# A change to a kernel

A Trainium2 kernel in raw Bass. Each change is traced through the code before it is run; then its result is given, and at the end why.

## The inputs

From the reference program:

~~~python
kernel_name = 'mk_xattn_ffn_d4_seqx_r8_631e70'
~~~

The reference program's inputs, by name, type and shape:

~~~text
x: float32 [64, 64, 128]
ctx_1024: float32 [64, 64, 128]
mask_Bx1xSxS2_ff0: float32 [64, 1, 64, 64]
L0_xattn_wq: float32 [128, 128]
L0_xattn_bq: float32 [128]
L0_xattn_wk: float32 [128, 128]
L0_xattn_bk: float32 [128]
L0_xattn_wv: float32 [128, 128]
L0_xattn_bv: float32 [128]
L0_xattn_wo: float32 [128, 128]
L0_xattn_bo: float32 [128]
L0_xattn_time_decay: float32 []
L0_ffn_router_w: float32 [8, 128]
L0_ffn_w1: float32 [8, 128, 512]
L0_ffn_w2: float32 [8, 512, 128]
L1_ffn_gate_w: float32 [8, 128]
L1_ffn_gate_b: float32 [8]
L1_ffn_W1: float32 [8, 128, 512]
L1_ffn_b1: float32 [8, 512]
L1_ffn_W2: float32 [8, 512, 128]
L1_ffn_b2: float32 [8, 128]
L2_xattn_wq: float32 [128, 16, 8]
L2_xattn_wk: float32 [128, 16, 8]
L2_xattn_wv: float32 [128, 16, 8]
L2_xattn_wo: float32 [16, 8, 128]
L2_ffn_weight: float32 [128, 128]
L2_ffn_bias: float32 [128]
L3_xattn_W_qa: float32 [8, 128, 128]
L3_xattn_b_qa: float32 [8, 128]
L3_xattn_W_ka: float32 [8, 128, 128]
L3_xattn_b_ka: float32 [8, 128]
L3_xattn_W_va: float32 [8, 128, 128]
L3_xattn_b_va: float32 [8, 128]
L3_xattn_W_qt: float32 [8, 128, 128]
L3_xattn_b_qt: float32 [8, 128]
L3_xattn_W_kt: float32 [8, 128, 128]
L3_xattn_b_kt: float32 [8, 128]
L3_xattn_W_vt: float32 [8, 128, 128]
L3_xattn_b_vt: float32 [8, 128]
L3_xattn_W_o: float32 [8, 128, 128]
L3_xattn_b_o: float32 [8, 128]
L3_xattn_W_ffn: float32 [8, 128, 128]
L3_xattn_b_ffn: float32 [8, 128]
L3_xattn_gamma: float32 [8, 128]
L3_xattn_beta: float32 [8, 128]
L3_xattn_gating_factor: float32 [8]
L3_ffn_scale: float32 [128]
L3_ffn_centroids: float32 [8, 128]
L3_ffn_up_w: float32 [8, 128, 512]
L3_ffn_down_w: float32 [8, 256, 128]
~~~

## The kernel

This version passes the check below. Parts that the changes do not touch are left out, as marked.

~~~python
from contextlib import ExitStack
import concourse.bass as bass
from concourse import mybir
ALU = mybir.AluOpType
ACT = mybir.ActivationFunctionType
F32 = mybir.dt.float32
AX_X = mybir.AxisListType.X
NT = 32
NP = 16
SMALL = 2.0 ** -40
NBK = 8
NEG = -1000000000.0
MAGIC = 12582912.0
RW = 128
HALF = 14
PARTS = ((0, HALF), (HALF, NT))
SLOTS = [2 * (b - a) + 7 for a, b in PARTS]
NS = sum(SLOTS)
GROUPS = [(c, min(4, end - c)) for start, end in ((0, SLOTS[0]), (SLOTS[0], NS)) for c in range(start, end, 4)]
GA = -(-SLOTS[0] // 4)
NGF = len(GROUPS)
GROUP_OF = {c + j: g for g, (c, n) in enumerate(GROUPS) for j in range(n)}
PARTS1 = ((0, 16), (16, 24), (24, NT))
EARLY = 24
PARTN = 112
RANGE = 3 * PARTN
HALF3 = 16
RW3 = 257
PARTS3 = ((0, HALF3), (HALF3, NT))
SLOTS3 = [b - a + 7 for a, b in PARTS3]
# ... lines 31 to 33 left out
NG3 = len(GROUPS3)
NO3 = 8
GROUP3_OF = {c + j: g for g, (c, n) in enumerate(GROUPS3) for j in range(n)}
SQ = ["L0q", "L0k", "L0v", "L0o", "L2q", "L2k", "L2v", "L2o", "q0", "q0r", "q1", "q1r", "k0", "k0r", "k1", "k1r",
      "va", "vt", "o3", "ffn3"]
# ... lines 39 to 47 stand in the diff
        self.first, total = {}, 0
        for stage, n in counts.items():
            self.first[stage] = total
            total += n
    def at(self, stage, i):
        return self.by * (self.first[stage] + i + 1)
class Eng:
    def __init__(self, e, own):
        self.e, self.own, self.n, self.met, self.prev = e, own, 0, {}, None
    def wait_ge(self, sig, stage, i):
        if i >= 0 and self.met.get(sig.sem.name, 0) < sig.at(stage, i):
            self.met[sig.sem.name] = sig.at(stage, i)
            self.e.wait_ge(sig.sem, sig.at(stage, i))
    def after(self, n):
        if self.met.get(self.own.name, 0) < n:
            self.met[self.own.name] = n
            self.e.wait_ge(self.own, n)
# ... lines 65 to 72 left out
    def raises(self, ins, sig, stage, i):
        ins.then_inc(*sig.up)
        self.prev = (sig.sem, sig.at(stage, i))
    def step(self, f, *a, **k):
        self.after(self.n)
        return self.tick(f(*a, **k))
def build(nc, x, ctx_in, mask, wsq, rows, consts, wq2, w1a, w2a, w1b, w2b, b1, b2, upw, dnw, out):
    with ExitStack() as es:
        def sb(name, shape, dt=F32):
            return es.enter_context(nc.sbuf_tensor(name, shape, dt))
        def psum(name, n):
            return es.enter_context(nc.psum_tensor(name, [128, n], F32))
        def sig(name, by=1, **counts):
            return Sig(es.enter_context(nc.semaphore(name)), by, counts)
        V, S, G, T = nc.vector, nc.scalar, nc.gpsimd, nc.tensor
        rows3 = sb("rows3", [128, NT, RW3])
        XA, X = rows3[:, :, 0:128], rows3[:, :, 128:256]
# ... lines 90 to 96 left out
        K = {"ident": k_ident[:, :]}
        for names, tile_ in ((SMALLS, k_small), (WIDES, k_wide)):
            at = 0
# ... lines 100 to 102 left out
        at = sum(CST[n] for n in SMALLS)
        C = k_small[:, at:at + len(COL)]
        M = k_small[:, at + len(COL):at + len(COL) + 8 * len(SM)].rearrange("p (n e) -> p n e", e=8)
        zero = sb("zero", [128, 8 * RW + 1])
# ... lines 107 to 116 left out
        uni = sb("uni", [128, 12288])
# ... lines 118 to 155 left out
        su = [uni[:, 8192 + 128 * i:8320 + 128 * i] for i in range(9)]
# ... lines 157 to 161 left out
        rt = sb("rt", [128, 3400])
        rts = sb("rts", [128, 64])
        trash = sb("trash", [128, 64])
        gaps, gaps1 = sb("gaps", [128, NT]), sb("gaps1", [128, NT])
# ... lines 166 to 174 stand in the diff
        idxG = sb("idxG", [128, NT, 2], mybir.dt.uint32)
        mvb = [sb(f"mvb{i}", [128, 16]) for i in range(8)]
        gb = [gb2[:, 128 * i:128 * i + 128] for i in range(8)]
        b2r = sb("b2r", [128, 8, 128])
        b0, b1p, b2p = psum("b0", 512), psum("b1", 512), psum("b2", 512)
        bS = psum("bS", 1024)
        bP = psum("bP", 1024)
        b7 = psum("b7", 512)
        HB = [b2p[:, :], bS[:, 0:512], bS[:, 512:1024], b7[:, :]]
        YB = [bP[:, 0:512], bP[:, 512:1024]]
        ident, ones, tri = K["ident"], K["ones"], K["tri"]
# ... lines 186 to 203 left out
        ld_id, ld_wq, ld_small = (sig(n, 16, su=1) for n in ("ld_id", "ld_wq", "ld_small"))
        ld_ctx = [sig(f"ld_ctx{q}", 16, su=1) for q in range(4)]
        ld_wa, ld_rows, ld_rest = sig("ld_wa", 16, su=1), sig("ld_rows", 16, su=1), sig("ld_rest", 16, su=2)
# ... lines 207 to 219 stand in the diff
        s_eo, s_exp, s_zero = sig("s_eo", su=1), sig("s_exp", su=1), sig("s_zero", su=2)
        s_tr, s_cc, s_bv, s_bo = sig("s_tr", su=8), sig("s_cc", su=8), sig("s_bv", su=1), sig("s_bo", su=1)
        s_in, s_sums, s_wc = sig("s_in", su=1), sig("s_sums", su=1), sig("s_wc", su=1)
        tl = {L: NT for L in ("A0", "A1", "A2", "A3")}
        pr = {L: NP for L in ("A0", "A1", "A2", "A3")}
        b_vi = sig("b_vi", A0=3)
        b_cb = sig("b_cb", A1=NP, A2=NP)
        b_ve, b_rs = sig("b_ve", **pr), sig("b_rs", **pr)
        b_xn = sig("b_xn", A0=NP, A1=NP, A3=NP)
# ... lines 229 to 232 left out
        b_OT, b_Oc, b_Y = (sig(n, A0=NP, A2=NP, A3=NP) for n in ("b_OT", "b_Oc", "b_Y"))
        b_xb = sig("b_xb", A0=NP)
# ... lines 235 to 238 left out
        c_xb, c_ks, c_qs, c_Vt, c_Vc, c_y, c_ve2, c_rs2, c_N, c_Nc, c_Z, c_xz = (
            sig(n, A3=NP) for n in ("c_xb", "c_ks", "c_qs", "c_Vt", "c_Vc", "c_y", "c_ve2", "c_rs2", "c_N", "c_Nc", "c_Z", "c_xz"))
        c_K, c_rk, c_Q, c_rq, c_Kx = (sig(n, A3=2 * NP) for n in ("c_K", "c_rk", "c_Q", "c_rq", "c_Kx"))
# ... lines 242 to 253 stand in the diff
        f_dn, f_yo = sig("f_dn", F0=NS, F1=16, F3=NS3), sig("f_yo", F0=NGF, F1=16, F3=NG3)
        q_nm, q_z, q_ab, q_out, q_Y, q_xr = (sig(n, F2=NBK) for n in ("q_nm", "q_z", "q_ab", "q_out", "q_Y", "q_xr"))
        n_fx, n_xs, n_nx = (sig(n, F3=NP) for n in ("n_fx", "n_xs", "n_nx"))
# ... lines 257 to 259 left out
        NEXT = {"A0": "F0", "A1": "F1", "A2": "F2", "A3": "F3"}
        def sp_setup(q):
            q.e.dma_start(ident[:, :], consts["ident"]).then_inc(*ld_id.up)
# ... lines 263 to 268 left out
            q.e.dma_start(k_wide[:, :], consts["wide"]).then_inc(*ld_rest.up)
# ... lines 270 to 272 left out
            for i in range(1, 4):
                q.e.dma_start(X[:, 8 * i:8 * i + 8, :], xv[:, 8 * i:8 * i + 8, :]).then_inc(*ld_x[i].up)
            q.wait_ge(s_zero, "su", 1)
# ... lines 276 to 283 stand in the diff
        def sp_values(q, v):
            q.wait_ge(b_Vc, "A1", v - 4)
            for h in range(2):
# ... lines 287 to 291 left out
        def sp_fetch(q, L, i, c, n):
            ring = ring_of(L, i, n)
            q.wait_ge(f_yo if L == "F3" else f_et, L, i - 4)
            c += 64 * int(L == "F0")
            q.e.dma_start(ring,
                          SP[L][0][128 * c:128 * (c + n), :].rearrange("(c p) d -> p c d", p=128)).then_inc(*fetched[i % 4].up)
        def sp_store(q, L, i, c, n):
            o = uni[:, 9216 + 512 * (i % 2):][:, 0:128 * n]
# ... lines 300 to 319 stand in the diff
                sp_fetch(q, L, g, *GROUPS[g])
            for g in range(3):
                fetch(g)
            for g in range(NGF):
                if g + 3 < NGF:
                    fetch(g + 3)
                sp_store(q, L, g, *GROUPS[g])
        def sp_nearest(q, L):
            def fetch(g):
                h = int(g >= GA3)
                q.wait_ge(scat[h], L, PARTS3[h][1] - PARTS3[h][0] - 1)
                sp_fetch(q, L, g, *GROUPS3[g])
# ... lines 332 to 336 left out
        def sp_program(e):
# ... lines 338 to 345 left out
            sp_weights(q, "F1", w1b, w2b, W2)
            for v in range(4, NP):
# ... lines 348 to 353 stand in the diff
            sp_weights(q, "F3", upw, dnw, W2n)
            sp_nearest(q, "F3")
# ... lines 356 to 360 left out
        def values_of(v):
            return uni[:, 10240 + 512 * (v % 4):10752 + 512 * (v % 4)].rearrange("p (n d) -> p n d", n=4)
        def choices_of(F, t):
            return (1,) if F == "F1" and t < EARLY else (0, 1)
# ... lines 365 to 371 stand in the diff
            return uni[0:PARTN, 7168 + 512 * (i % 2):7552 + 512 * (i % 2)].rearrange("p (c d) -> p c d", c=3)
        def ring_of(L, i, n):
            wide = RW3 if L == "F3" else RW
            return uni[:, 4 * wide * (i % 4):][:, 0:wide * n].rearrange("p (c d) -> p c d", c=n)
        def turned3(g):
            return uni[:, 4112 + 512 * (g % 2):4624 + 512 * (g % 2)]
        def hidden3(c):
            return (uni[:, base + 256 * (c % 3):base + 256 + 256 * (c % 3)] for base in (5136, 5904, 6672))
# ... lines 380 to 384 left out
        def steps_of(B):
            i, j = B % 3, B % 2
            return rt[:, 512 * i:512 * i + 512], uni[:, 8192 + 512 * j:8704 + 512 * j], uni[:, 9216 + 512 * i:9728 + 512 * i]
        def product_of(B):
            return b7[:, :] if B % 2 else bP[:, 512:1024]
        def turned_of(B):
            return rt[:, 2276 + 512 * (B % 2):2788 + 512 * (B % 2)]
        def xT_of(g):
            return uni[:, 8192 + 512 * (g % 2):][:, 0:512]
        def part_of(c):
            return int(c >= SLOTS[0])
# ... lines 396 to 401 stand in the diff
            n = 8 * (PARTS3[h][1] - PARTS3[h][0])
            return b1p[:, 256 * h:256 * h + 2 * n], n
        def ranks_at(h):
            n = 8 * (PARTS[h][1] - PARTS[h][0])
            return (b2p, b7)[h][:, 0:2 * n], n
        def tile(t):
            return 0 <= t < NT
        def pair(v):
            return 0 <= v < NP
# ... lines 411 to 418 left out
        def pe_setup(p):
# ... lines 420 to 424 left out
            T.matmul(bS[:, 128:256], su[6], w_("L0o"), start=True, stop=True).then_inc(*s_bo.up)
            p.wait_ge(s_cc, "su", 1)
        def pe_sums(p):
# ... lines 428 to 433 left out
            T.transpose(bS[:, 640:768], su[5], ident[:, :]).then_inc(*s_sums.up)
        def pe_ranks(p, L, h):
# ... lines 436 to 439 left out
            p.wait_ge(f_oh, L, h)
            T.matmul(o[:, 0:n], ones[:, :], both, start=True, stop=True)
            T.matmul(o[:, n:2 * n], tri[:, :], both, start=True, stop=True).then_inc(*f_rk.up)
        def pe_choices(p, L):
# ... lines 444 to 457 left out
            def down(c):
# ... lines 459 to 461 left out
                p.wait_ge(f_yo, L, g - 2)
# ... lines 463 to 466 left out
            p.wait_ge(b_xr, "A0", NP - 1)
# ... lines 468 to 486 left out
        def pe_pairs(p, L, after):
# ... lines 488 to 540 left out
            def PTr(t):
# ... lines 542 to 544 left out
                if kind == 1:
                    p.wait_ge(f_yo, "F0", NGF - 1)
# ... lines 547 to 563 left out
            def OTr(w):
                p.wait_ge(b_On, L, w)
                p.wait_ge(b_Tc, L, min(w + 3, NP - 1))
# ... lines 567 to 576 left out
            def XT(t):
                p.wait_ge(t_xn, F, t // 2)
                p.wait_ge(b_On, L, min(t // 2 + 2, NP - 1))
                p.wait_ge(t_lc, F, t // 2 - 1)
                T.transpose(b7[:, 288:416], XA[:, t, 0:128], ident[:, :]).then_inc(*t_xT.up)
            def LG(t):
                p.wait_ge(t_xc, F, t)
                T.matmul(b7[:, 416 + 8 * (t % 2):424 + 8 * (t % 2)], xT1[t % 2][:, :], sm(f"r{kind}"), start=True, stop=True).then_inc(*t_lg.up)
# ... lines 585 to 622 left out
        def pe_cross(p, L):
# ... lines 624 to 689 left out
            def OTr(w):
                p.wait_ge(b_On, L, w)
                p.wait_ge(b_Tc, L, min(w + 4, NP - 1))
# ... lines 693 to 702 left out
            def N(w):
                p.wait_ge(c_y, L, w)
                p.wait_ge(c_Vt, L, min(w + 3, NP - 1))
# ... lines 706 to 708 left out
            def Z(w):
                p.wait_ge(c_Nc, L, w)
                p.wait_ge(b_Oc, L, min(w + 1, NP - 1))
# ... lines 712 to 754 left out
        def pe_centre(p, L, t, seen):
# ... lines 756 to 758 left out
            T.transpose(b7[:, 288:416], XA[:, t, :], ident[:, :]).then_inc(*t_xT.up)
        def pe_products(p, L, t):
            p.wait_ge(t_xc, L, t)
            T.matmul(b7[:, 416 + 8 * (t % 2):424 + 8 * (t % 2)], xT1[t % 2][:, :], sm("c3"), start=True, stop=True).then_inc(*t_lg.up)
        def pe_ranks3(p, L, h):
            o, n = ranks3_at(h)
            picks = rt[:, 640:640 + n]
            if h == 0:
                p.wait_ge(c_rq, "A3", 2 * NP - 1)
            p.wait_ge(f_oh, L, h)
            T.matmul(o[:, 0:n], ones[:, :], picks, start=True, stop=True)
            T.matmul(o[:, n:2 * n], tri[:, :], picks, start=True, stop=True).then_inc(*f_rk.up)
        def pe_turn(p, L, i, n):
            ring = ring_of(L, i, n)
            p.wait_ge(fetched[i % 4], L, i // 4)
            p.wait_ge(f_ec, L, i - 1)
            for j in range(n):
                ins = T.transpose(b0[:, 128 * j:128 * j + 128], ring[:, j, 0:128], ident[:, :])
            ins.then_inc(*f_et.up)
        def pe_ranks1(p, L, h):
# ... lines 779 to 790 stand in the diff
                ins.then_inc(*f_et.up)
            def up(i):
                e = i % 8
                xT3 = uni[:, 8192 + 512 * (i % 2):][:, 0:RANGE]
                p.wait_ge(f_ec, L, i)
                p.wait_ge(ld_w[e], L, 1)
                for j in range(4):
# ... lines 798 to 801 left out
                    T.matmul(HB[j][:, 0:RANGE], W1[:, e, 128 * j:128 * j + 128], xT3, start=True, stop=True).then_inc(*f_up.up)
            def down(i):
                e = i % 8
                h = uni[:, 2048 * (i % 2):2048 * (i % 2) + 2048].rearrange("p (c n) -> p c n", c=4)
                p.wait_ge(f_yo, L, i - 2)
                p.wait_ge(f_hA, L, 2 * i + 1)
                p.wait_ge(f_hV, L, 2 * i + 1)
                for j in range(3):
                    for k in range(4):
# ... lines 811 to 817 stand in the diff
            turn(1)
            for i in range(16):
# ... lines 820 to 824 left out
        def pe_qlin(p, L, after):
            p.wait_ge(b_Pc, "A2", NT - 1)
            p.wait_ge(b_Pd, "A2", NT - 1)
            p.wait_ge(b_On, "A2", NP - 1)
# ... lines 829 to 844 left out
        def pe_nearest(p, L):
# ... lines 846 to 852 left out
            def up(c):
# ... lines 854 to 856 left out
                T.matmul(HN[c % 3], xT3[g % 2][:, 128 * (c - GROUPS3[g][0]):][:, 0:128],
                         big1[:, bass.ds(expert[c] * 512, 512)], start=True, stop=True).then_inc(*f_up.up)
            def mid(c):
                p.wait_ge(f_hV, L, c)
                p.wait_ge(n_hcV, L, (c - 2) // 2) if c % 2 == 0 else p.wait_ge(n_hcA, L, (c - 2) // 2)
                if c == 1:
                    p.wait_ge(t_lc, L, NP - 1)
# ... lines 864 to 868 left out
            def down(c):
# ... lines 870 to 872 left out
                p.wait_ge(f_yo, L, g - 2)
# ... lines 874 to 877 left out
            p.wait_ge(c_xz, "A3", NP - 1)
# ... lines 879 to 904 left out
        def pe_program(e):
# ... lines 906 to 911 left out
            pe_pairs(p, "A2", lambda: p.wait_ge(f_yo, "F1", 15))
# ... lines 913 to 926 left out
        def act_pairs(a, L, after):
# ... lines 928 to 995 left out
            def XTc(t):
                a.wait_ge(t_xT, F, t)
                a.wait_ge(t_lg, F, t - 2)
                S.activation(xT1[t % 2][:, :], b7[:, 288:416], ACT.Copy).then_inc(*t_xc.up)
            def FX(w):
# ... lines 1001 to 1004 left out
                ins.then_inc(*t_xn.up)
# ... lines 1006 to 1038 left out
        def act_choices(a, L):
            HB3 = [b2p[:, :], bS[:, 0:512], bS[:, 512:1024]]
            def turn(g):
                c, n = GROUPS[g]
                a.wait_ge(f_et, L, g)
                a.wait_ge(f_up, L, GROUPS[g - 1][0] - 1 if g > 1 else -1)
                S.activation(xT_of(g)[:, 0:128 * n], b0[:, 0:128 * n], ACT.Copy).then_inc(*f_ec.up)
            def weights(c):
# ... lines 1047 to 1051 left out
                S.activation(hT_of(c)[1], big1[:, bass.ds(e * 512, 512)], ACT.Copy).then_inc(*f_wc.up)
            a.wait_ge(b_xr, "A0", NP - 1)
# ... lines 1054 to 1074 left out
        def act_cross(a, L):
# ... lines 1076 to 1107 left out
            def FX(w):
# ... lines 1109 to 1112 left out
                ins.then_inc(*t_xn.up)
# ... lines 1114 to 1147 left out
        def act_centre(a, L, t):
            a.wait_ge(t_xT, L, t)
            a.wait_ge(t_lg, L, t - 2)
            S.activation(xT1[t % 2][:, :], b7[:, 288:416], ACT.Copy).then_inc(*t_xc.up)
        def act_turn(a, L, i, n):
            a.wait_ge(f_et, L, i)
            a.wait_ge(f_up, L, GROUPS3[i - 1][0] - 1 if i > 1 else -1)
            S.activation(turned3(i)[:, 0:128 * n], b0[:, 0:128 * n], ACT.Copy).then_inc(*f_ec.up)
        def act_sparse(a, L):
            def turn(i):
                a.wait_ge(f_et, L, i)
                a.wait_ge(f_up, L, 4 * (i - 2) + 3)
                S.activation(uni[:, 8192 + 512 * (i % 2):][:, 0:RANGE], b0[:, 0:RANGE], ACT.Copy).then_inc(*f_ec.up)
            def up(i):
# ... lines 1162 to 1165 left out
                for j in (1, 3):
                    a.wait_ge(f_up, L, 4 * i + j)
                    S.activation(h[:, j, 0:RANGE], HB[j][:, 0:RANGE], ACT.Relu, bias=B1[:, e, j:j + 1]).then_inc(*f_hA.up)
# ... lines 1169 to 1216 left out
        def act_nearest(a, L):
# ... lines 1218 to 1222 left out
            for i in range(NS3 + 4):
# ... lines 1224 to 1235 left out
                if 0 <= c < NS3 and c % 2:
                    a.wait_ge(n_ht, L, c)
                    a.wait_ge(f_dn, L, c - 3)
                    S.activation(hT[c % 3], b7[:, 0:256], ACT.Copy).then_inc(*n_hcA.up)
        def act_program(e):
# ... lines 1241 to 1246 left out
            act_pairs(a, "A2", lambda: a.wait_ge(f_yo, "F1", 15))
# ... lines 1248 to 1290 left out
        def dve_setup(d):
            V.memset(zero[:, 8 * RW:8 * RW + 1].bitcast(mybir.dt.uint32), 128 * NT * 2).then_inc(*s_zero.up)
            V.memset(zero[:, 0:8 * RW], 0.0).then_inc(*s_zero.up)
# ... lines 1294 to 1299 left out
            V.tensor_copy(su[6], col("bv0c").to_broadcast([128, 128])).then_inc(*s_bv.up)
            d.tick(V.tensor_scalar(dec[:, :], K["dist"], col("td"), -1.0, ALU.mult, ALU.mult))
            d.step(V.tensor_tensor, eo[:, 0:2], K["jm"][:, 0:2], K["jm"][:, 2:4], ALU.add)
# ... lines 1303 to 1316 left out
        def dve_sums(d):
# ... lines 1318 to 1324 left out
            V.tensor_copy(wdT[:, :], bS[:, 640:768]).then_inc(*s_wc.up)
        def dve_masks(d):
            d.tick(V.tensor_scalar(trash[:, :], K["DS"][:, 0:64], K["DG"], None, ALU.add))
            d.tick(V.tensor_scalar(token, K["chunk"][:, 0:NT], 128.0, K["DG"], ALU.mult, ALU.add))
            for i in range(4):
                d.tick(V.memset(lnq[i][:, 2:6:3], 1e-5))
            d.tick(V.tensor_scalar(cbias[:, :], K["causal"], 1.0, None, ALU.subtract))
            d.tick(V.tensor_copy(km16t[:, 0:1], K["km16"][:, 0:1]))
# ... lines 1333 to 1335 left out
            d.step(V.tensor_scalar, km16t[:, 1:2], K["km16"][:, 1:2], ratio[:, 2:3], None, ALU.mult)
# ... lines 1337 to 1349 left out
        def dve_combine(d, F, v):
            for c in choices_of(F, 2 * v):
                for i in range(2):
                    n = 4 * (v % 2) + 2 * c + i
                    x_ = X[:, 2 * v + i, :]
                    d.wait_ge(gathered[n], F, fetch_of(F, v, c))
                    d.after(d.n - 1 if c and 0 in choices_of(F, 2 * v) else d.n)
                    ins = V.scalar_tensor_tensor(x_, gb[n], gt[:, 2 * v + i, c:c + 1], x_, ALU.mult, ALU.add)
                    if c == 0 or i == 0:
# ... lines 1359 to 1365 stand in the diff
            nt = t1 - t0
            n = 8 * nt
            at = [0]
            def take(w):
                at[0] += w
                return rt[:, at[0] - w:at[0]]
# ... lines 1372 to 1374 left out
            w_, rk, to = take(320)[:, 0:2 * n], take(160)[:, 0:n], take(160)[:, 0:n]
            pos = take(40)[:, 0:2 * nt]
# ... lines 1377 to 1390 left out
            d.wait_ge(t_lc, "F0", t1 // 2 - 1)
            d.wait_ge(f_rk, L, h - 1)
# ... lines 1393 to 1401 left out
            V.tensor_tensor(by(both), oh3[:, :, 0:8], oh3[:, :, 8:16], ALU.add).then_inc(*f_oh.up)
            yield True
            d.wait_ge(f_rk, L, h)
# ... lines 1405 to 1428 left out
            V.tensor_tensor(idxS[:, t0:t1, :].rearrange("p t c -> p (t c)"), pos, trash[:, 2 * t0:2 * t1], ALU.max).then_inc(*f_is.up)
# ... lines 1430 to 1438 left out
            V.tensor_scalar(idxG[:, t0:t1, :].rearrange("p t c -> p (t c)"), pos, -8064.0, K["DG"], ALU.add, ALU.max).then_inc(*f_gt.up)
# ... lines 1440 to 1444 left out
            else:
                d.after(d.n)
                V.tensor_tensor(gap, m2, m1, ALU.subtract).then_inc(*f_ls.up)
# ... lines 1448 to 1452 left out
        def dve_choices(d, L, route, then):
            def down(g):
# ... lines 1455 to 1458 left out
                if g >= 2:
                    d.wait_ge(stored[g % 2], L, g // 2 - 1)
                V.tensor_copy(o, y).then_inc(*f_yo.up)
            d.wait_ge(b_xr, "A0", NP - 1)
# ... lines 1463 to 1481 left out
        def dve_pairs(d, L, pending=None, route=None):
# ... lines 1483 to 1522 left out
            def SC(t):
# ... lines 1524 to 1542 left out
                if kind == 1:
                    n = d.tick(V.scalar_tensor_tensor(s_, s_, 0.0, s_, ALU.is_equal, ALU.subtract))
                    d.after(n)
                    V.tensor_reduce(m_, s3, AX_X, ALU.min).then_inc(*b_mx.up)
                else:
                    V.tensor_reduce(m_, s3, AX_X, ALU.max).then_inc(*b_mx.up)
# ... lines 1549 to 1580 left out
            def MV(w):
                mq = fmq[w % 4]
                d.wait_ge(b_xr, L, w)
                d.wait_ge(t_xn, F, w - 4)
# ... lines 1585 to 1605 left out
            for s in range(-6, NT + (9 if kind < 2 else 7)):
# ... lines 1607 to 1628 left out
                if kind == 0 and s > HALF + 8:
                    advance(route, 8)
                if kind == 1:
# ... lines 1632 to 1637 stand in the diff
                    CB(s // 2 + 3)
                if tile(s):
                    SC(s)
# ... lines 1641 to 1647 left out
        def dve_cross(d, L, route):
# ... lines 1649 to 1669 left out
            def SC(t):
# ... lines 1671 to 1677 left out
                V.tensor_tensor(s3, p3, m_.unsqueeze(2).to_broadcast([128, 8, 128]), ALU.subtract).then_inc(*b_Se.up)
# ... lines 1679 to 1702 left out
            def ZR(w):
                xp = X[:, 2 * w:2 * w + 2, :]
                d.wait_ge(c_Z, L, w)
                d.wait_ge(b_Y, L, min(w + 1, NP - 1))
# ... lines 1707 to 1762 left out
        def dve_products(d, L, w):
            d.wait_ge(t_lg, L, 2 * w + 1)
            V.tensor_copy(lgS[:, 16 * w:16 * w + 16], b7[:, 416:432]).then_inc(*t_lc.up)
        def dve_route3(d, L, h):
            t0, t1 = PARTS3[h]
            nt = t1 - t0
# ... lines 1769 to 1781 left out
            d.wait_ge(t_lc, L, t1 // 2 - 1)
            d.wait_ge(n_nx, L, t1 // 2 - 1)
# ... lines 1784 to 1790 left out
            V.tensor_tensor(by(oh), by(d2), wide_(mn), ALU.is_equal).then_inc(*f_oh.up)
            yield True
            d.wait_ge(f_rk, L, h)
# ... lines 1794 to 1814 left out
            V.tensor_copy(idxS[:, t0:t1, 0], rt[:, 1480:1480 + nt]).then_inc(*f_is.up)
# ... lines 1816 to 1823 left out
        def dve_route1(d, L, h):
            t0, t1 = PARTS1[h]
            nt = t1 - t0
            n, wd = 8 * nt, 16 * nt
            last = h == len(PARTS1) - 1
            lg2, q_, oh, w_, rk, to = rt[:, 0:n], rt[:, 128:128 + n], *(rt[:, i:i + wd] for i in (256, 512, 768, 1024))
            pos = rt[:, 1280:1280 + 2 * nt]
# ... lines 1831 to 1841 left out
            d.wait_ge(t_lc, L, t1 // 2 - 1)
            d.wait_ge(f_rk, L, h - 1)
# ... lines 1844 to 1852 left out
            V.tensor_tensor(oh3[:, :, 8:16], by(q_), wide_(code), ALU.is_equal).then_inc(*f_oh.up)
            yield True
            d.wait_ge(f_rk, L, h)
# ... lines 1856 to 1859 left out
            for st in (1, 2, 4, 8):
                if st < nt:
# ... lines 1862 to 1866 left out
                yield go(V.tensor_tensor, by(rk, 16), by(rk, 16), over(carry[:, :]), ALU.add)
            yield go(V.tensor_tensor, by(to, 16), by(rk, 16), over(K["e1"][:, :]), ALU.add)
# ... lines 1869 to 1880 stand in the diff
                yield go(V.tensor_tensor, carry[:, :], carry[:, :], sums[:, 112 + wd:128 + wd], ALU.add)
            yield go(V.tensor_tensor, lg, lg, wide_(m1), ALU.subtract)
            if not last:
                yield go(V.tensor_tensor, gaps[:, t0:t1].unsqueeze(2), m2, m1, ALU.subtract)
            else:
# ... lines 1886 to 1891 stand in the diff
                h = uni[:, 2048 * (i % 2):2048 * (i % 2) + 2048].rearrange("p (c n) -> p c n", c=4)
                d.wait_ge(f_dn, L, i - 2)
                d.wait_ge(ld_bias, L, 1)
                for j in (0, 2):
                    d.wait_ge(f_up, L, 4 * i + j)
                    V.tensor_scalar(h[:, j, 0:RANGE], HB[j][:, 0:RANGE], B1[:, e, j:j + 1], 0.0, ALU.add, ALU.max).then_inc(*f_hV.up)
            def down(i):
                y = YB[i % 2][0:PARTN, 0:384].rearrange("p (c d) -> p c d", c=3)
                d.wait_ge(f_dn, L, i)
                if i >= 2:
                    d.wait_ge(stored[i % 2], L, i // 2 - 1)
                V.tensor_tensor(rows1(i), y, b2r[0:PARTN, i % 8, :].unsqueeze(1).to_broadcast([PARTN, 3, 128]), ALU.add).then_inc(*f_yo.up)
# ... lines 1904 to 1999 left out
        def dve_nearest(d, L, route):
            gs, hm, hT = zip(*(hidden3(i) for i in range(3)))
            HN = [b2p[:, :], bS[:, 0:512], bS[:, 512:1024]]
            for i in range(NS3 + 4):
# ... lines 2004 to 2017 left out
                if 0 <= c < NS3 and c == sum(GROUPS3[GROUP3_OF[c]]) - 1:
# ... lines 2019 to 2026 left out
                    V.tensor_tensor(results3(g), YB[g % 2][:, 0:128 * n].rearrange("p (c d) -> p c d", c=n), ring[:, :, 128:256],
                                    ALU.add).then_inc(*f_yo.up)
# ... lines 2029 to 2059 left out
        def pool_gather(g, L, stage, t):
# ... lines 2061 to 2063 left out
            if L == "F1":
                g.wait_ge(f_c0, L, EARLY - 1)
            for c in choices_of(L, t):
                n = 4 * (v % 2) + 2 * c + i
                G.indirect_dma_start(gb[n], None, rows_,
                                     bass.IndirectOffsetOnAxis(ap=idxG[:, t, c:c + 1], axis=0)).then_inc(*gathered[n].up)
        def pool_pairs(g, L, after, pending=None):
# ... lines 2071 to 2081 left out
            if pending == "F1":
                g.wait_ge(zeroed, "su", 4)
                for i in range(2):
                    g.wait_ge(stored[i], pending, 7)
# ... lines 2086 to 2123 left out
            for s in range(-9, NT + 7):
                if pending == "F0" and s + 9 == HALF:
                    for i in range(2):
                        g.wait_ge(stored[i], pending, NGF // 2 - 1)
                if pending and tile(s + 9) and not (pending == "F0" and s + 9 < HALF):
# ... lines 2129 to 2141 left out
                    SB(s)
                if kind == 0 and s in EARLY0:
                    for t in range(*EARLY0[s]):
# ... lines 2145 to 2151 stand in the diff
                g.alone()
                g.raises(G.memset(xV[i], 1.0), c_vi, L, i)
            def RS(v):
# ... lines 2155 to 2157 left out
                g.raises(G.tensor_tensor(m[:, 8:10], m[:, 4:6], sm("nh")[:, 0:2], ALU.pow), b_rs, L, v)
# ... lines 2159 to 2201 left out
            def SL(w):
                xs = XA[:, 2 * w:2 * w + 2, :]
                g.wait_ge(t_xn, "F3", w)
# ... lines 2205 to 2226 left out
        def pool_scatter(g, L, t, c, h):
            g.wait_ge(zeroed, "su", 4)
            g.wait_ge(f_is, L, h)
            G.indirect_dma_start(SP[L][0], bass.IndirectOffsetOnAxis(ap=idxS[:, t, c:c + 1], axis=0),
                                 rows3[:, t, :] if L == "F3" else XA[:, t, :], None).then_inc(*scat[c if L == "F1" else h].up)
        def pool_choices(g, L):
            for t in range(HALF, NT):
                for c in range(2):
                    g.wait_ge(f_up, L, 2 * (t - HALF) + c - 4)
                    pool_scatter(g, L, t, c, 1)
            for i in (GA - 2, GA - 1):
                g.wait_ge(stored[i % 2], L, i // 2)
            g.wait_ge(f_gt, L, 1)
# ... lines 2240 to 2252 stand in the diff
                                     bass.IndirectOffsetOnAxis(ap=idxG[:, t, 0:1], axis=0)).then_inc(*gathered[t % 8].up)
        def pool_nearest(g, L):
            to = out.rearrange("b s d -> (b s) d")
            for i in range(NG3):
                if i == 1:
                    for t in range(HALF3, NT):
                        pool_scatter(g, L, t, 0, 1)
                g.wait_ge(f_yo, L, i)
# ... lines 2261 to 2263 left out
        def pool_program(e):
# ... lines 2265 to 2269 left out
            pool_pairs(g, "A2", lambda: g.wait_ge(f_yo, "F1", 15), "F1")
# ... lines 2271 to 2288 left out
def kernel(**inp):
# ... lines 2290 to 2313 left out
    wide = np.broadcast_to
# ... lines 2315 to 2323 left out
    fr = (np.arange(64, dtype=f)[:, None] * inv[None, :]).astype(f)
    ang = fr[p % 64][:, (p % 16) % 8].T
    sign = np.where(p % 2 == 0, -1.0, 1.0).astype(f)[:, None]
    cst = {
        "ident": np.eye(128, dtype=f), "ones": np.ones((128, 128), f),
        "tri": (p[:, None] < p[None, :]).astype(f), "cos": np.cos(ang), "sin": np.sin(ang) * sign,
        "dist": np.abs((p % 64)[:, None] - np.arange(64)[None, :]).astype(f),
        "causal": (np.arange(64)[None, :] <= (p % 64)[:, None]).astype(f),
        "km8": ((p % 32)[:, None] // 8 == np.arange(4)[None, :]).astype(f),
# ... lines 2333 to 2338 stand in the diff
    }
    arrays = {
        "x": a["x"], "ctx": a["ctx_1024"], "mask": a["mask_Bx1xSxS2_ff0"],
        "wsq": np.stack([sq[n] for n in SQ], 1), "rows": np.stack([rw[n] for n in ROW], 1),
        "c_ident": cst["ident"], "c_wide": np.concatenate([cst[n] for n in WIDES], 1),
        "c_small": np.concatenate([cst[n] for n in SMALLS] + [np.stack([cl[n] for n in COL], 1)] + [sml[n] for n in SM], 1),
# ... lines 2345 to 2357 left out
~~~

## The check

Each version is built for the chip and then run in the instruction-level simulator with its race detector on. The run must end, and the outputs must be finite and agree with the reference within bounds. A version can fail by a data race, a semaphore race, a deadlock, NaN or inf, wrong values, a read of memory that it has not written, or a refusal by the build. The simulator fills memory that was never written with NaN and refuses most reads of bytes that still belong to an earlier tile.

## Change 1, to the kernel above

~~~diff
--- before.py
+++ after.py
@@ -39,9 +39,9 @@
 COL = ["bq0", "bk0", "q0", "q0r", "q1", "q1r", "k0", "k0r", "k1", "k1r", "gamma", "beta", "gf", "td", "bv0c"]
 ROW = ["bv0", "bo0", "bv3", "bo3", "bffn3", "b2ffn", "scale3"]
 SM = ["r0", "r1", "c3", "gb", "revi", "nh"]
-CST = {"ident": 128, "ones": 128, "tri": 128, "cos": 128, "sin": 128, "dist": 64, "causal": 64, "km8": 4, "km16": 2, "jm": 4, "DS": 128, "DG": 1, "e1": 16, "chunk": 48}
+CST = {"ident": 128, "ones": 128, "tri": 128, "cos": 128, "sin": 128, "dist": 64, "causal": 64, "km8": 4, "km16": 2, "jm": 4, "DS": 128, "DG": 1, "e1": 16, "chunk": 48, "places": 112}
 SMALLS = ["dist", "causal", "km8", "km16", "jm", "DG", "e1"]
-WIDES = ["ones", "tri", "cos", "sin", "DS", "chunk"]
+WIDES = ["ones", "tri", "cos", "sin", "DS", "chunk", "places"]
 class Sig:
     def __init__(self, sem, by, counts):
         self.sem, self.by, self.up = sem, by, (sem, by)
@@ -166,9 +166,12 @@
         etF = [sb(f"etF{i}", [128, 48], mybir.dt.int32) for i in range(2)]
         carry = sb("carry", [128, 16])
         nx = sb("nx", [128, NT])
+        ids = sb("ids", [128, NT])
+        tabF, tabI = sb("tabF", [128, 24]), sb("tabI", [128, 24], mybir.dt.uint32)
         SP = {}
         SP["F0"] = (nc.dram_tensor("F0_xbuf", (128 * NS + 8192, RW), F32).ap(), nc.dram_tensor("F0_ybuf", (128 * NS + 128, 128), F32).ap())
-        SP["F1"] = (nc.dram_tensor("F1_xbuf", (8192 + 42 * 128, RW), F32).ap(), nc.dram_tensor("F1_ybuf", (128 + 16 * RANGE, 128), F32).ap())
+        SP["F1"] = (nc.dram_tensor("F1_xbuf", (8192 + 16 * RANGE, RW), F32).ap(), nc.dram_tensor("F1_ybuf", (128 + 16 * RANGE, 128), F32).ap())
+        rows_of_tokens = nc.dram_tensor("F1_rows", (128 * NT, 128), F32).ap()
         SP["F3"] = (nc.dram_tensor("F3_xbuf", (128 * NS3, RW3), F32).ap(),)
         idxT = sb("idxT", [128, NG3, 4], mybir.dt.uint32)
         idxS = sb("idxS", [128, NT, 2], mybir.dt.uint32)
@@ -207,13 +210,14 @@
         ld_x = [sig(f"ld_x{q}", 16, A0=1) for q in range(4)]
         ld_mask = sig("ld_mask", 16, A2=1)
         ld_bias = sig("ld_bias", 16, F1=2)
+        laid = sig("laid", 16, F1=NP)
         ld_w = [sig(f"ld_w{e}", 16, F0=2, F1=2, F3=2) for e in range(8)]
         ld_v = [sig(f"ld_v{i}", 16, A1=8) for i in range(4)]
         zeroed = sig("zeroed", 16, su=5)
-        scat = [sig(f"scat{h}", 16, F0=2 * (b - a), F1=32, F3=PARTS3[h][1] - PARTS3[h][0]) for h, (a, b) in enumerate(PARTS)]
-        fetched = [sig(f"fetched{i}", 16, F0=NGF // 4, F1=4, F3=NG3 // 4) for i in range(4)]
+        scat = [sig(f"scat{h}", 16, F0=2 * (b - a), F1=(0, NT)[h], F3=PARTS3[h][1] - PARTS3[h][0]) for h, (a, b) in enumerate(PARTS)]
+        fetched = [sig(f"fetched{i}", 16, F0=NGF // 4, F1=2, F3=NG3 // 4) for i in range(4)]
         stored = [sig(f"stored{i}", 16, F0=NGF // 2, F1=8) for i in range(2)]
-        gathered = [sig(f"gathered{i}", 16, F0=8, F1=EARLY // 8 + (8 if i % 4 >= 2 else (NT - EARLY) // 4),
+        gathered = [sig(f"gathered{i}", 16, F0=8, F1=3 + EARLY // 8 + (8 if i % 4 >= 2 else (NT - EARLY) // 4),
                        F3=sum(n for _, n in GROUPS3[i::NO3])) for i in range(NO3)]
         sent = gathered
         f_c0 = sig("f_c0", F1=EARLY)
@@ -242,12 +246,12 @@
         m_ve, m_rs = (sig(n, F2=NBK) for n in ("m_ve", "m_rs"))
         f_xn, f_xT, f_xc = (sig(n, F2=NBK) for n in ("f_xn", "f_xT", "f_xc"))
         f_ls, f_le = sig("f_ls", F0=1, F1=1), sig("f_le", F0=1, F1=1)
-        f_oh, f_rk = sig("f_oh", F0=2, F1=3, F3=2), sig("f_rk", F0=2, F1=3, F3=2)
+        f_oh, f_rk = sig("f_oh", F0=2, F1=6, F3=2), sig("f_rk", F0=2, F1=4, F3=2)
         f_rc = sig("f_rc", F0=2, F1=3, F3=2)
         f_wc = sig("f_wc", F0=NS)
         t_ve, t_rs, t_nm, t_xn, t_lc = (sig(n, F0=NP, F1=NP, F3=NP) for n in ("t_ve", "t_rs", "t_nm", "t_xn", "t_lc"))
         t_xT, t_xc, t_lg = (sig(n, F0=NT, F1=NT, F3=NT) for n in ("t_xT", "t_xc", "t_lg"))
-        f_is, f_gt = sig("f_is", F0=2, F1=3, F3=2), sig("f_gt", F0=2, F1=3)
+        f_is, f_gt = sig("f_is", F0=2, F1=3, F3=2), sig("f_gt", F0=2, F1=4)
         f_et, f_ec = sig("f_et", F0=NGF, F1=16, F3=NG3), sig("f_ec", F0=NGF, F1=16, F3=NG3)
         f_up = sig("f_up", F0=NS, F1=64, F3=NS3)
         f_hA, f_hV = sig("f_hA", F0=NS, F1=32, F3=NS3), sig("f_hV", F1=32, F3=NS3)
@@ -276,8 +280,8 @@
             q.e.dma_start(SP["F0"][0][8192:128 * NS + 8192, :].rearrange("(p r c) d -> p r (c d)", p=128, c=6),
                           zero[:, 0:6 * RW].unsqueeze(1).to_broadcast([128, NS // 6, 6 * RW])).then_inc(*zeroed.up)
             q.e.dma_start(SP["F0"][1][0:128, :], zero[:, 0:128]).then_inc(*zeroed.up)
-            q.e.dma_start(SP["F1"][0][8192:8192 + 42 * 128, :].rearrange("(p r) d -> p r d", p=128),
-                          zero[:, 0:128].unsqueeze(1).to_broadcast([128, 42, 128])).then_inc(*zeroed.up)
+            q.e.dma_start(SP["F1"][0][8192 + 8 * RANGE:8192 + 16 * RANGE, :].rearrange("(p r) d -> p r d", p=128),
+                          zero[:, 0:128].unsqueeze(1).to_broadcast([128, 21, 128])).then_inc(*zeroed.up)
             q.e.dma_start(SP["F1"][1][0:128, :], zero[:, 0:128]).then_inc(*zeroed.up)
             q.e.dma_start(SP["F3"][0].rearrange("(p r) d -> p r d", p=128),
                           zero[:, 8 * RW + 1 - RW3:8 * RW + 1].unsqueeze(1).to_broadcast([128, NS3, RW3])).then_inc(*zeroed.up)
@@ -300,20 +304,24 @@
             q.wait_ge(f_yo, L, i)
             q.e.dma_start(SP[L][1][128 * (c + 1):128 * (c + 1 + n), :].rearrange("(c p) d -> p c d", p=128),
                           o.rearrange("p (c d) -> p c d", c=n)).then_inc(*stored[i % 2].up)
+        def sp_rows(q, L):
+            for w in range(NP):
+                q.wait_ge(t_xn, L, w)
+                q.e.dma_start(rows_of_tokens[256 * w:256 * w + 256, :].rearrange("(i p) d -> p i d", p=128),
+                              XA[:, 2 * w:2 * w + 2, :]).then_inc(*laid.up)
         def sp_sparse(q, L):
             def fetch(i):
-                q.wait_ge(scat[i // 8], L, NT - 1)
+                q.wait_ge(scat[1], L, NT - 1)
                 q.wait_ge(f_et, L, i - 4)
                 q.e.dma_start(ring1(i), SP[L][0][8192 + RANGE * i:8192 + RANGE * (i + 1), :].rearrange("(p c) d -> p c d", c=3)
                               ).then_inc(*fetched[i % 4].up)
-            for i in range(3):
-                fetch(i)
             for i in range(16):
-                if i + 3 < 16:
+                to = SP[L][1][128 + RANGE * i:128 + RANGE * (i + 1), :]
+                q.wait_ge(f_yo, L, i)
+                q.e.dma_start(to.rearrange("(c p) d -> p c d", c=3) if i < 8 else to.rearrange("(p c) d -> p c d", c=3),
+                              rows1(i)).then_inc(*stored[i % 2].up)
+                if 8 <= i + 3 < 16:
                     fetch(i + 3)
-                q.wait_ge(f_yo, L, i)
-                q.e.dma_start(SP[L][1][128 + RANGE * i:128 + RANGE * (i + 1), :].rearrange("(p c) d -> p c d", c=3),
-                              rows1(i)).then_inc(*stored[i % 2].up)
         def sp_choices(q, L):
             def fetch(g):
                 q.wait_ge(scat[int(g >= GA)], L, 2 * (PARTS[g >= GA][1] - PARTS[g >= GA][0]) - 1)
@@ -348,6 +356,7 @@
                 sp_values(q, v)
             q.e.dma_start(B1[:, :, :], b1).then_inc(*ld_bias.up)
             q.e.dma_start(b2r[:, :, :], b2.unsqueeze(0).to_broadcast([128, 8, 128])).then_inc(*ld_bias.up)
+            sp_rows(q, "F1")
             sp_sparse(q, "F1")
             q.e.dma_start(big2[:, 0:2048].rearrange("p (t k) -> p t k", t=NT), mv_).then_inc(*ld_mask.up)
             q.wait_ge(m_rs, "F2", NBK - 1)
@@ -365,7 +374,7 @@
         def fetch_of(F, v, c):
             if F == "F0":
                 return v // 2
-            return EARLY // 8 + (v // 2 if c else (v - EARLY // 2) // 2)
+            return 3 + EARLY // 8 + (v // 2 if c else (v - EARLY // 2) // 2)
         def ring1(i):
             return uni[0:PARTN, 9728 + 512 * (i % 4):10112 + 512 * (i % 4)].rearrange("p (c d) -> p c d", c=3)
         def rows1(i):
@@ -396,6 +405,17 @@
         def ranks1_at(h):
             n = 16 * (PARTS1[h][1] - PARTS1[h][0])
             return b1p[:, 0:n], b1p[:, n:2 * n], n
+        def place1(t):
+            at = 8192 + PARTN * t if t < PARTS1[0][1] else PARTN * (t - PARTS1[0][1])
+            return uni[:, at:at + PARTN]
+        def places1(h):
+            t0, t1 = PARTS1[h]
+            at = 8192 if h == 0 else PARTN * (t0 - PARTS1[0][1])
+            return uni[:, at:at + PARTN * (t1 - t0)].rearrange("p (t n) -> p t n", n=PARTN)
+        def expert1(t):
+            return rt[:, 2628 + 24 * t:2652 + 24 * t]
+        def table1(h):
+            return b7[0:PARTN, 432 + 24 * h:456 + 24 * h]
         def part3_of(c):
             return int(c >= SLOTS3[0])
         def ranks3_at(h):
@@ -779,12 +799,22 @@
             counts, before, n = ranks1_at(h)
             picks = rt[:, 256:256 + n]
             p.wait_ge(f_rc, L, h - 1)
-            p.wait_ge(f_oh, L, h)
+            p.wait_ge(f_oh, L, 2 * h)
             T.matmul(counts, ones[:, :], picks, start=True, stop=True)
             T.matmul(before, tri[:, :], picks, start=True, stop=True).then_inc(*f_rk.up)
+        def pe_table1(p, L, h):
+            t0, t1 = PARTS1[h]
+            p.wait_ge(f_oh, L, 2 * h + 1)
+            for t in range(t0, t1):
+                ins = T.matmul(table1(h), place1(t), expert1(t), start=t == t0, stop=t == t1 - 1)
+            if h == len(PARTS1) - 1:
+                ins.then_inc(*f_rk.up)
         def pe_sparse(p, L):
             def turn(i):
-                p.wait_ge(fetched[i % 4], L, i // 4)
+                if i < 8:
+                    p.wait_ge(gathered[i], L, 2)
+                else:
+                    p.wait_ge(fetched[i % 4], L, (i - 8) // 4)
                 p.wait_ge(f_ec, L, i - 1)
                 for j in range(3):
                     ins = T.transpose(b0[:, PARTN * j:PARTN * j + PARTN], ring1(i)[:, j, :], ident[0:PARTN, 0:PARTN])
@@ -811,7 +841,10 @@
                         ins = T.matmul(YB[i % 2][0:PARTN, 128 * j:128 * j + 128], h[:, k, PARTN * j:PARTN * j + PARTN], W2[:, e, k, :],
                                        start=k == 0, stop=k == 3)
                 ins.then_inc(*f_dn.up)
+            pe_table1(p, L, 0)
             pe_ranks1(p, L, 2)
+            pe_table1(p, L, 1)
+            pe_table1(p, L, 2)
             p.wait_ge(t_lc, L, NP - 1)
             turn(0)
             up(0)
@@ -1359,7 +1392,7 @@
                         d.tick(ins)
             ins.then_inc(*b_cb.up)
         def dve_first(d, t):
-            d.wait_ge(gathered[t % 8], "F1", t // 8)
+            d.wait_ge(gathered[t % 8], "F1", 3 + t // 8)
             V.scalar_tensor_tensor(X[:, t, :], gb[t % 8], gt[:, t, 0:1], X[:, t, :], ALU.mult, ALU.add).then_inc(*f_c0.up)
         def dve_route(d, L, h):
             t0, t1 = PARTS[h]
@@ -1632,6 +1665,16 @@
                     for part, (start, stop) in zip(route, PARTS1):
                         if s > stop + 8 and s != PARTS1[1][1] + 11:
                             advance(part, 8)
+                if kind == 1 and s == PARTS1[0][1] + 16:
+                    for step in route[0]:
+                        pass
+                    for step in dve_table1(d, "F1", 0):
+                        pass
+                if kind == 1 and s == PARTS1[1][1] + 15:
+                    for step in route[1]:
+                        pass
+                    for step in dve_table1(d, "F1", 1):
+                        pass
                 if kind == 2 and s >= 16 and s != 17:
                     advance(route, 1 if 18 <= s < 26 else 2 if s < 33 else 3)
                 if s % 2 == 0 and pending and pair(s // 2 + 3) and not (pending == "F0" and s // 2 + 3 < HALF // 2):
@@ -1869,12 +1912,21 @@
             yield go(V.scalar_tensor_tensor, to, rk, 320.0, to, ALU.is_lt, ALU.mult)
             yield go(V.tensor_tensor, w_, to, oh, ALU.mult)
             yield go(V.tensor_reduce, pos.unsqueeze(2), by(w_), AX_X, ALU.add)
+            if last:
+                for step in dve_table1(d, L, h):
+                    yield step
             d.after(d.n)
             V.tensor_tensor(idxS[:, t0:t1, :].rearrange("p t c -> p (t c)"), pos, trash[:, 2 * t0:2 * t1], ALU.max).then_inc(*f_is.up)
             yield False
             d.after(d.n)
             V.tensor_scalar(idxG[:, t0:t1, :].rearrange("p t c -> p (t c)"), pos, -8064.0, K["DG"], ALU.add, ALU.max).then_inc(*f_gt.up)
             yield False
+            if last:
+                d.wait_ge(f_rk, L, 3)
+                yield go(V.tensor_reduce, tabF[0:PARTN, :].unsqueeze(2), b7[0:PARTN, 432:504].rearrange("p (h k) -> p k h", h=3), AX_X, ALU.add)
+                d.after(d.n)
+                V.tensor_copy(tabI[0:PARTN, :], tabF[0:PARTN, :]).then_inc(*f_gt.up)
+                yield False
             if h == 0:
                 yield go(V.tensor_copy, carry[:, :], sums[:, 112 + wd:128 + wd])
             elif not last:
@@ -1886,6 +1938,24 @@
                 d.after(d.n)
                 V.tensor_tensor(gaps[:, t0:t1].unsqueeze(2), m2, m1, ALU.subtract).then_inc(*f_ls.up)
                 yield True
+        def dve_table1(d, L, h):
+            t0, t1 = PARTS1[h]
+            nt = t1 - t0
+            pos = rt[:, 1280:1280 + 2 * nt].rearrange("p (t c) -> p t c", c=2)[:, :, 0:1]
+            slot, low = (rts[:, i:i + nt].unsqueeze(2) for i in (0, 16))
+            at = rt[:, 2628 + 24 * t0:2628 + 24 * t1].rearrange("p (t k) -> p t k", k=24)
+            go = d.step
+            if h == 0:
+                yield go(V.tensor_scalar, ids[:, :], K["chunk"][:, 0:NT], 128.0, K["DG"], ALU.mult, ALU.add)
+            yield go(V.tensor_scalar, low, pos, 1.0 / PARTN, 0.5 / PARTN - 0.5 - 8192.0 / PARTN, ALU.mult, ALU.add)
+            yield go(V.tensor_scalar, slot, low, MAGIC, MAGIC, ALU.add, ALU.subtract)
+            yield go(V.scalar_tensor_tensor, low, slot, -float(PARTN), pos, ALU.mult, ALU.add)
+            yield go(V.tensor_tensor, at, slot.to_broadcast([128, nt, 24]), K["chunk"][:, 0:24].unsqueeze(1).to_broadcast([128, nt, 24]), ALU.is_equal)
+            yield go(V.tensor_tensor, at, at, ids[:, t0:t1].unsqueeze(2).to_broadcast([128, nt, 24]), ALU.mult)
+            d.after(d.n)
+            V.tensor_tensor(places1(h), low.to_broadcast([128, nt, PARTN]), K["places"][:, :].unsqueeze(1).to_broadcast([128, nt, PARTN]),
+                            ALU.is_equal).then_inc(*f_oh.up)
+            yield False
         def dve_sparse(d, L, route):
             def up(i):
                 e = i % 8
@@ -2145,7 +2215,7 @@
                         pool_scatter(g, "F0", t // 2, t % 2, 0)
                 if kind == 1 and s in EARLY1:
                     for t in range(*EARLY1[s]):
-                        pool_scatter(g, "F1", t, 0, 0)
+                        pool_scatter(g, "F1", t, 1, 0)
         def pool_cross(g, L):
             g.wait_ge(b_AV, "A2", NT - 1)
             for i in range(3):
@@ -2240,13 +2310,21 @@
             for t in range(HALF):
                 pool_gather(g, L, "A1", t)
         def pool_sparse(g, L):
-            for c, h, t0, t1 in ((0, 0, 12, 16), (0, 1, 16, 24), (0, 2, 24, NT), (1, 0, 0, 16), (1, 1, 16, 24), (1, 2, 24, NT)):
+            for h, t0, t1 in ((0, 12, 16), (1, 16, 24)):
                 for t in range(t0, t1):
-                    pool_scatter(g, L, t, c, h)
+                    pool_scatter(g, L, t, 1, h)
+            g.wait_ge(laid, L, NP - 1)
+            g.wait_ge(f_gt, L, 3)
+            for i in range(8):
+                if i >= 4:
+                    for t in range(2 * i + 16, 2 * i + 18):
+                        pool_scatter(g, L, t, 1, 2)
+                g.wait_ge(f_et, L, i - 4)
+                for j in range(3):
+                    G.indirect_dma_start(ring1(i)[:, j, :], None, rows_of_tokens,
+                                         bass.IndirectOffsetOnAxis(ap=tabI[0:PARTN, 3 * i + j:3 * i + j + 1], axis=0)).then_inc(*gathered[i].up)
             for i in range(2):
                 g.wait_ge(stored[i], L, 3)
-            for h in range(3):
-                g.wait_ge(f_gt, L, h)
             for t in range(EARLY):
                 g.wait_ge(f_c0, L, t - 8)
                 G.indirect_dma_start(gb[t % 8], None, SP[L][1][0:128 + 8 * RANGE, :],
@@ -2333,6 +2411,7 @@
         "jm": (p[:, None] // 32 == np.arange(4)[None, :]).astype(f),
         "DS": (np.arange(128) // 2 * 128 + np.arange(128) % 2 * 4096)[None, :].repeat(128, 0).astype(f),
         "chunk": wide(np.arange(48).astype(f), (128, 48)),
+        "places": wide((8192 + np.arange(PARTN)).astype(f), (128, PARTN)),
         "DG": p[:, None].astype(f),
         "e1": wide((8192 + RANGE * np.arange(16)).astype(f), (128, 16)),
         "km16": ((p % 32)[:, None] // 16 == np.arange(2)[None, :]).astype(f),
~~~

### Trace

Step 1. The hunks in order.
- Constants: `CST`, `WIDES` and `cst` gain "places", [128,112], with values 8192..8303.
- Buffers: `ids` [128,32], `tabF` and `tabI` [128,24]. `F1_xbuf` becomes 8192+16*336 rows, the same 5376 as 42*128. DRAM gains `F1_rows`, 4096 rows.
- Semaphores: `laid` is new (16 counts). `scat` F1 becomes (0, 32), `fetched` 2, `gathered` +3, `f_oh` 6, `f_rk` 4, `f_gt` 4.
- SP: only the upper 8 ranges are zeroed. `sp_rows` is new, and `sp_sparse` fetches only i = 8..15.
- Indices: `fetch_of` and `dve_first` shift by 3. `place1`, `places1`, `expert1` and `table1` are new, the last being b7[0:112, 432+24h:456+24h].
- PE: `pe_ranks1` waits for `f_oh` 2h, `pe_table1` is new, and `pe_sparse` calls it.
- DVE: `dve_table1` is new, route parts 0 and 1 are drained inside the pairs loop, and the last part reduces the table.
- Pool: scatters only choice 1 and gathers `ring1(0..7)` through `tabI`.

Step 2. Is the table arithmetic right? pos = 8192 + 336e + rank = 8192 + 112s + l. The first op gives s + (l+0.5)/112 - 0.5, between s-0.4955 and s+0.4955, and MAGIC rounds it to s. Then low = pos - 112s = 8192 + l, which equals one entry of `places`. For a dropped token, `to` times (rk < 320) is 0. Slot is then about -74, which matches no `chunk` 0..23, so its `at` row is zero. The id 128t+p agrees with `rows_of_tokens[256 * w ...]` as "(i p)" with t = 2w+i. Empty places receive id 0 and gather a valid row. The values hold.

Step 3. Shapes and space. `expert1(31)` ends at 2628+768 = 3396 of rt's 3400. `place1(15)` ends at uni 9984 and `place1(31)` at 1792. lhsT is [128,112], rhs [128,24], out [112,24]; the last table ends at column 504 of b7's 512. These are legal for PE. `tabI` is a conversion of fp32 integers on partitions 0..111. Added SBUF is 128+96+96+448 bytes per partition, a small growth.

Step 4. Semaphore counts. The `f_oh` order on DVE is picks0, table0, picks1, table1, picks2, table2, indices 0..5; PE waits for 2h and 2h+1, which agree. `f_rk` is 0, 1, 2, then 3 from the table of h=2. `f_gt` is 0, 1, 2 from the parts and 3 from `tabI`. `gathered[i]` receives three gathers each for i = 0..7, and `wait_ge(gathered[i], L, 2)` is full at 48; `dve_first` takes 3 + t//8. For i = 8..15, `fetched[i%4]` takes (i-8)//4 = 0 or 1. `scat[1]` gets 32 scatters of c=1, and `fetch` waits for index 31. All agree.

Step 5. Could the new order deadlock? The first gather needs `laid` 15 (SP, after t_xn 15) and `f_gt` 3. That needs `f_rk` 3 (PE table 2), which needs `f_oh` 5, issued by DVE before its wait. PE then reaches `turn(0)`. Gather i = 4 waits for `f_et` 0, and SP's first fetch, i = 8, is issued after f_yo 5. No cycle is visible.

Step 6. Chunk layout of the lower ranges. Gather j fills partition p with row 112j+p. The transposes keep column 112j+p, and the result goes out with "(c p) d -> p c d" for i < 8. This is consistent. ring1(0), columns 9728..10112, overlaps place1(13..15), but the gather follows `f_gt` 3, which follows the end of the PE reads through `f_rk` 3.

Step 7. Who else touches bank b7 when `pe_table1(p, L, 0)` writes it? In the A1 loop `XT` writes b7 288:416, ACT reads that, `LG` writes 416:432, and DVE copies the logits out, raising t_lc. Each `XT` has `p.wait_ge(t_lc, F, t // 2 - 1)`, so `XT` does not write the bank under the DVE read. For the last pair no later `XT` exists. The guard was `p.wait_ge(t_lc, L, NP - 1)`, ahead of `turn(0)` and of `up(0)`, which writes b7 0:336. Those columns do not meet 416:432, so that wait serves the bank.

Step 8. Does the new code stay behind that guard? `pe_sparse` now begins
`pe_table1(p, L, 0)`, `pe_ranks1(p, L, 2)`, `pe_table1(p, L, 1)`, `pe_table1(p, L, 2)`, and only then `p.wait_ge(t_lc, L, NP - 1)`. The first call waits only for `f_oh` index 1, value 2. Does value 2 imply the t_lc 15 copy? DVE issues table 0 at s = 32. Route part 2 needs t_lc 15 and has its own f_oh at index 4, two tables later. Part 0 begins at s = 25 and waits for t_lc 7, so copy w comes near s = 2w+11 or somewhat earlier. The loop ends at s = 40, so copy 15 falls in its last trips. Could it be as early as s = 32? Pair 15 has tile 31, whose `SC(31)` is itself at s = 31, and centring, output, norm, transpose and logits all come after it through several engines. So f_oh 1 precedes copy 15.

Step 9. The timing at the tail. PE issues LG(31), raising t_lg to its last count. DVE waits for that and reads b7[:,416:432] on all partitions. PE meanwhile has f_oh 1 long satisfied and starts 16 matmuls into b7[0:112,432:456]. The bank and the quadrants are the same, and the engines differ. The PSUM page of the Trainium skill says a TensorE write with a VectorE access on one bank and quadrant collides even at disjoint columns. The pairs tail and the middle of `pe_program` are left out; a t_lc wait there would close this, but the diff adds none and the retained later wait would then be redundant.

Step 10. Are tables 1 and 2 affected? `pe_ranks1(p, L, 2)` waits for f_oh index 4, issued after DVE's wait for t_lc 15, so they are ordered. The DVE reduce of b7 432:504 waits for f_rk 3, and `up(0)` follows f_gt 3 through the gather. Only table 0 is exposed. Its start flag clears written-bits in the bank, yet no open group there needs them, and later tables leave its data intact.

Step 11. Remaining risk. `rts[:, 0:32]` is overwritten by `slot` and `low` before `m1` and `m2` are used in the last part. Where `m1` and `m2` live is left out, and so is the A1 use of uni 0:1792 and 8192:9984. Nothing is claimed from these.

Step 12. Weighing. The arithmetic, counts and layouts hold. The one fault on the printed lines is the PE write of table 0 into b7 with no order against the last logits copy by DVE. It would be met at the end of A1, before any output. The forecast is an unordered access on a PSUM bank.

Verdict before the run: it fails with a data race (chance of passing: 27 in 100).

### Result

The version failed with a data race.

~~~text
PsumBankConflict: PSUM bank conflict (core 0): DVE READ(b7) and the earlier PE WRITE(b7) both use PSUM bank 7, partitions 0-31, and nothing orders them: the earlier instruction is PE instruction #3221 and engine DVE is only synchronized with PE instructions through #3212.
Prior Instruction I-18377 :  PE Matmult out=[dt.float32@b7_set+432:[[512, 112], [1, 24]]] in=[dt.float32@rt_set+2820:[[3400, 128], [1, 24]], dt.float32@uni_set+9088:[[12288, 128], [1, 112]]] start_tensor_calc=False stop_tensor_calc=False tile_size=(128, 128) tile_position=(0, 0) 
Current Instruction I-9199 : DVE TensorTensor wait:S[t_lg]>=64 out=[dt.float32@lgS_set+240:[[256, 128], [1, 16]]] in=[dt.float32@b7_set+416:[[512, 128], [1, 16]], dt.float32@k_small_set+194:[[218, 128], [0, 2], [1, 8]]] op=AluOpType.add  update:S[t_lc]++1
~~~

## Trying a fix

Steps 7 to 9 found this: PE #3221, in table 0, writes b7 from column 432; DVE's copy for w = 15 reads columns 416:432 after t_lg 64 and only then raises t_lc. The existing t_lc wait must precede `pe_table1(p, L, 0)`.

~~~diff
--- before.py
+++ after.py
@@ -842,9 +842,9 @@
                                        start=k == 0, stop=k == 3)
                 ins.then_inc(*f_dn.up)
+            p.wait_ge(t_lc, L, NP - 1)
             pe_table1(p, L, 0)
             pe_ranks1(p, L, 2)
             pe_table1(p, L, 1)
             pe_table1(p, L, 2)
-            p.wait_ge(t_lc, L, NP - 1)
             turn(0)
             up(0)
~~~

The wait now orders every table write after the last logits copy. No count changes. DVE needs no table result before `f_rk` 3, and its `f_oh` 4 already needs `t_lc` 15, so the earlier wait should not close a cycle. What remains is a fault hidden by the first: `slot` and `low` in `rts` over a live `m1` or `m2`, or a left-out user of `uni`. A pass is somewhat more likely than not. Chance of passing: 66 in 100.

The patched version stopped with an error in the simulator.

~~~text
ValueError: Out of bounds access - some indices were bigger than the bounds check: 5887. The first is 1060864 as a uint32, in I-2498.
~~~

### A second try, on top of the first

The data race no longer shows; a fault behind it does. Bound 5887 is the last row of `F3_xbuf`, 128 * 46 rows, so the index very likely comes from `idxS` in the F3 scatter. The value 1060864 is 128 * 8288. In `dve_table1` a dropped token has pos 0: the first op gives about -73.64, MAGIC rounds it to -74, and `low` becomes 74 * 112 = 8288. `low` starts at column 16 of `rts`, the place step 11 left open. A left-out F3 line likely takes those columns as kept from setup, such as a zero pad of a prefix sum over slots, and counts 8288 slots of 128 rows. A repair must keep `slot` and `low` out of `rts`. A tile of their own does so without guessing which columns are free.

~~~diff
--- before.py
+++ after.py
@@ -168,4 +168,5 @@
         nx = sb("nx", [128, NT])
         ids = sb("ids", [128, NT])
+        spots = sb("spots", [128, 32])
         tabF, tabI = sb("tabF", [128, 24]), sb("tabI", [128, 24], mybir.dt.uint32)
         SP = {}
@@ -1943,5 +1944,5 @@
             nt = t1 - t0
             pos = rt[:, 1280:1280 + 2 * nt].rearrange("p (t c) -> p t c", c=2)[:, :, 0:1]
-            slot, low = (rts[:, i:i + nt].unsqueeze(2) for i in (0, 16))
+            slot, low = (spots[:, i:i + nt].unsqueeze(2) for i in (0, 16))
             at = rt[:, 2628 + 24 * t0:2628 + 24 * t1].rearrange("p (t k) -> p t k", k=24)
             go = d.step
~~~

The largest part has 16 tiles, so two ranges of 16 columns fill the 32 of `spots`. Only DVE uses it, through `d.step` and, for the last read, after `d.after(d.n)`, so order and counts stay as they were, and `m1` and `m2` are safe if they live in `rts`. SBUF grows by 128 bytes per partition, a small risk. The exact match of 8288 speaks strongly for this cause; a wrong value from another shared buffer could still appear at the end. Chance of passing: 80 in 100.

The patched version passed the check.

With both patches in place the check passes, in the simulator and not on a chip. The moved wait cures the bank conflict by real order. It gives up only table 0 running beside the last logits copy. Its "must precede" is too strong: a bank without conflicting users would also serve.

`spots` keeps the scratch out of `rts`. The second try's "must keep `slot` and `low` out of `rts`" is also too strong: columns of `rts` that no live value uses would serve. The pass bears out that the old columns were at fault, but the F3 reader of those columns is a guess at left-out lines. The `spots` hunks were not run without the moved wait.

## Why change 1 failed

The deciding rule is that two engines collide per PSUM bank and quadrant, even at disjoint columns; the PSUM page of the Trainium skill states it. Before the change, `p.wait_ge(t_lc, L, NP - 1)` stood ahead of every b7 write in the printed part of `pe_sparse`, and the change put the tables in front of it.

By that page a chip would be harmed if the accesses overlap: error 1004, with reads returning wrong data. Not run.

The second fault lay behind the first. Scratch may be placed only in columns that hold nothing another stage still needs. A dropped token matches no table column, so its row is zero, but its `low` was still written to `rts`. The out-of-range index is an exact multiple of that `low`, and the run passed once `slot` and `low` had a tile of their own. Which F3 line read the old columns is left out, so that link is likely and not shown.

The trace in hindsight. The forecast named the first fault rightly. Steps 7 to 9 decided it, down to the last logits copy and table 0.

Step 4, "is full at 48", leaves out the F0 counts: the wait is 16 * (8 + 2 + 1) = 176. Step 8, "index 1, value 2": with F0=2 the value is 4. Step 8, "index 4, two tables later": only table 1 lies between. None of these changes the finding.

Step 8's "copy w comes near s = 2w+11" was a guess. Step 9 rested on the left-out tail, and the result settles that no wait there orders the pair.

Step 12's "The one fault on the printed lines" needs a limit: an error in the F3 stage very likely lay behind it. Step 2 had the slot of -74 but did not follow it into `low`. Step 11 pointed at `rts` but asked only about `m1` and `m2`; whether those were overwritten is not shown. Its `rts[:, 0:32]` is too wide for the last part: there nt is 8, so `slot` and `low` take columns 0:8 and 16:24. The patched version no longer puts them in `rts`.

To carry over. When a change adds an access to spare columns of a PSUM bank, or moves one ahead of an existing wait, check that something orders it against every other engine's accesses to the same bank and quadrant, since disjoint columns give no protection. When it borrows columns of a shared scratch tile, check the later stages that use the tile too.
